# A change to a kernel

A Trainium2 kernel in raw Bass. Each change is traced through the code before it is run; then its result is given, and at the end why.

## The inputs

From the reference program:

~~~python
kernel_name = 'mk_seq_postln_d1_jaxref_r8_88e634'
~~~

The reference program's inputs, by name, type and shape:

~~~text
L0_attn_hidden_states: float32 [4, 512, 256]
L0_attn_Wq: float32 [256, 256]
L0_attn_Wk: float32 [256, 256]
L0_attn_Wv: float32 [256, 256]
L0_attn_Wb: float32 [256, 8]
L0_attn_conv_q: float32 [256, 4]
L0_attn_conv_k: float32 [256, 4]
L0_attn_conv_v: float32 [256, 4]
L0_attn_norm_w: float32 [32]
L0_attn_Wo: float32 [256, 256]
L0_ffn_Wr: float32 [256, 8]
L0_ffn_Wg: float32 [8, 256, 176]
L0_ffn_Wu: float32 [8, 256, 176]
L0_ffn_Wd: float32 [8, 176, 256]
~~~

## The kernel

This version passes the check below. Parts that the changes do not touch are left out, as marked.

~~~python
from contextlib import ExitStack
import concourse.bass as bass
from concourse import mybir
F32 = mybir.dt.float32
F32R = mybir.dt.float32r
F16 = mybir.dt.float16
I32 = mybir.dt.int32
ALU = mybir.AluOpType
ACT = mybir.ActivationFunctionType
AX = mybir.AxisListType
P = 128
B, T, D = 4, 512, 256
H, DH, TAPS = 8, 32, 4
HG, HL = 2, 4
C = 32
NC = T // C
G = HG * NC
KT = D // P
TT = T // P
E, I, TOP = 8, 176, 2
F = E * I
FT = F // P
BANK = 512
L2_EPS, RMS_EPS, LN_EPS = 1e-6, 1e-5, 1e-5
V_FLOOR = 1e-6
MAGIC = float(0x5F3759DF)
HT_CHUNKS = [(0, 4), (4, 8), (8, FT)]
NHT = len(HT_CHUNKS)
STEPS = TT * E + 5
DVE_PREPARE, DVE_MIX, DVE_EXPERTS = 14, 153, 25
def wide(ap):
    return ap.bitcast(F32)
def blocks(ap):
    return ap.rearrange("p (g i) -> p g i", i=C)
def along(ap, n):
    return ap.unsqueeze(2).broadcast_to((ap.shape[0], ap.shape[1], n))
def build(nc, x, wq, wk, wv, wb, cq, ck, cv, norm_w, wo, wr, wg, wu, wd, out):
    ctx = ExitStack()
    FIRST, LAST = 0, B - 1
    def sb(name, shape, dt=F32):
        return ctx.enter_context(nc.sbuf_tensor(name, shape, dt))
    def sem(name):
        return ctx.enter_context(nc.semaphore(name))
    with ctx:
# ... lines 45 to 55 left out
        before = sb("before", [P, E, E])
# ... lines 57 to 64 left out
        R = sb("R", [P, G, 2 * C])
        A = sb("A", [P, C * C])
        X = sb("X", [P, C * C])
        beta, nbeta, th = sb("beta", [P, G]), sb("nbeta", [P, G]), sb("th", [P, G])
        ss, rs, rt = (sb(n, [P, 3 * G + HG]) for n in ("ss", "rs", "rt"))
        ri = sb("ri", [P, 3 * G + HG], I32)
        v_sum, v_beta, o_eps = sb("v_sum", [P, HG]), sb("v_beta", [P, G]), sb("o_eps", [P, HG])
        v_row, v_all = th, sb("v_all", [P, 1])
        x2 = sb("x2", [P, TT, D])
        stats, mv = sb("stats", [P, TT, 6]), sb("mv", [P, TT, 2])
        x2T_hi, x2T_lo = (sb(f"x2T_{s}", [P, KT, T], F32R) for s in ("hi", "lo"))
        cw = sb("cw", [P, TT, E])
        sg = sb("sg", [P, 2, I])
        h = sb("h", [P, F])
        hT_hi, hT_lo = (sb(f"hT_{s}", [P, 2, 4, P], F32R) for s in ("hi", "lo"))
        stats2, mv2 = sb("stats2", [P, TT, 6]), sb("mv2", [P, TT, 2])
        va2, rs2, rt2 = sb("va2", [P, TT]), sb("rs2", [P, TT]), sb("rt2", [P, TT])
        ri2 = sb("ri2", [P, TT], I32)
        xin = y[:, 0, :].rearrange("p (t n) -> p t n", t=TT)
        sq = y[:].rearrange("p j n -> p (j n)")
        btr = y[:, 2, 0:T]
        xres = y[:, 2, :].rearrange("p (t n) -> p t n", t=TT)
        v_scale = rs[:, 2 * G:2 * G + HG]
        so, ro, to, io = (a[:, 2 * G + HG:] for a in (ss, rs, rt, ri))
# ... lines 89 to 92 left out
        Y = zb[:, 0:256]
# ... lines 94 to 102 left out
        on, sqo = big[:, 0:G * C], big[:, G * C:2 * G * C]
        x1 = xres
        WU_h = R[:].rearrange("p g n -> p (g n)").bitcast(F16).rearrange("p (s g n) -> p s g n", s=2, n=2 * C)
        rhs_h = [a.bitcast(F16).rearrange("p (g n) -> p g n", n=2 * C) for a in (A[:], zb[:])]
        S_h = A[:].bitcast(F16).rearrange("p (s r c n) -> p s r c n", s=2, r=HG, c=NC)
        of_hi, of_lo = (w[:].rearrange("p k t -> p (k t)") for w in (xT_hi, xT_lo))
        yout = x2
        wb_wide = A[:, 0:KT * P].rearrange("p (k n) -> p k n", k=KT)
        def pieces():
            for e in range(E):
                yield gu_hi[:, :, e, :], gu_lo[:, :, e, :], (wg[e], wu[e]), KT
            for f in range(0, FT, 2):
                n = min(2, FT - f)
                yield wd_hi[:, f:f + n, :], wd_lo[:, f:f + n, :], wd.rearrange("e i n -> (e i) n")[f * P:(f + n) * P, :], n
        PIECES = list(pieces())
        slots = [h[:, k * KT * 2 * I:(k + 1) * KT * 2 * I] for k in range(2)]
        def slot(j):
            hi = PIECES[j][0]
            n = hi.shape[1] * hi.shape[2]
            return slots[j % 2][:, 0:n].rearrange("p (t n) -> p t n", t=hi.shape[1])
        def loaded(j):
            return 16 * sum(2 if i < E else 1 for i in range(j % 2, j + 1, 2))
        BETWEEN = [range(0, 2), range(2, 6), range(6, 10), range(10, 14)]
        def earlier(b, k):
            return not isinstance(b, int) or b >= k
        TRANSPOSE_AT = {4: (0, 0), 7: (0, 1), 1: (1, 2)}
        EARLY = 2
        DOWN_AT = {6: (0, 0), 1: (1, 1), 3: (1, 2)}
        def due(table, n):
            t, e = divmod(n, E)
            if e in table and 0 <= t - table[e][0] < TT:
                return t - table[e][0], table[e][1]
            return None
        pa = ctx.enter_context(nc.psum_tensor("pa", [P, 4, BANK], F32))
        pg = [ctx.enter_context(nc.psum_tensor(f"pg{i}", [P, BANK], F32)) for i in range(2)]
        ph = ctx.enter_context(nc.psum_tensor("ph", [P, BANK], F32))
        py = ctx.enter_context(nc.psum_tensor("py", [P, BANK], F32))
# ... lines 140 to 142 left out
        names = """ld_x ld_res ld_small ld_w ld_slot0 ld_slot1 st_out
# ... lines 144 to 148 left out
            M_hi M_lo bdM_low Q_hi Q_lo bdQe_low
            bdP_done inv_done mul_done TT_done bdT_done mm2_done wu_done mm4_done m_done n_done
            mm3_done qe_done pu_done mt_done bdM_done qet_done bdQe_done s_done rec_done o_ready
            otok_done sqo_done ro_done on_done of_done of_hi_done of_lo_done wo_ready x1_done pm_done down_done x2_done
            x2T_ready x2T_hi_done x2T_lo_done lg_ready lm_done exp_done cw_done
            gu_ready silu2_done h_done hT_ready hT_hi_done hT_lo_done y1_done out_ok
            setup roots_done quarter_done y_top_done pool_y_done pool_x_done dve_0 dve_p dve_a dve_m pool_a""".split()
        s = {n: sem(n) for n in names}
        PROJECT_AT = {1: 0, 2: 1, 3: 2, 4: 3, 5: 4, 6: 5, 8: 6}
        BETA_AT = 2
        CONVOLVE_AT = {3 + n: (2 * n, 2 * n + 1) for n in range(9)}
        EXPERT_AT = {c: 22 + c - 8 for c in range(8, NC - 1)}
        SHARE = 2
        TAIL = 29
        A3, X3 = (m[:].rearrange("p (i j) -> p i j", j=C) for m in (A, X))
        pool_prod = y[:, 1:3, :].rearrange("p j n -> p (j n)")
        x_top_prod = halves[0][:].rearrange("p s n -> p (s n)").bitcast(F32)
        S, Q = C // 2, C // 4
        def Y3(k, size):
            return Y[:, k * size * size:(k + 1) * size * size].rearrange("p (i j) -> p i j", j=size)
        def cube(buffer, at, rows, columns, depth):
            return buffer[:, at:at + rows * columns * depth].rearrange("p (i c j) -> p i c j", c=columns, j=depth)
        def multiply(eng, out4, left, right):
            k4 = out4.shape
            return eng.tensor_tensor(out4, left.unsqueeze(2).broadcast_to(k4), right.rearrange("p j c -> p c j").unsqueeze(1).broadcast_to(k4), ALU.mult)
        def y_cubes(buffer):
            return cube(buffer, 0, Q, Q, S), cube(buffer, Q * Q * S, Q, Q, Q)
        def y_products(eng, buffer, r0):
            left, right = y_cubes(buffer)
            rows = slice(S + r0, S + r0 + Q)
            return (multiply(eng, left, A3[:, rows, 0:S], X3[:, 0:S, 0:Q]),
                    multiply(eng, right, A3[:, rows, Q:S], X3[:, Q:S, Q:S]))
        def bank_of(n):
            return 1 + (n + 2) % 3
        def steps(step, first, last):
            if step:
                for n in range(first, last):
                    step(n)
# ... lines 187 to 189 left out
        def _(sp):
            def load_x(b):
                if b is not FIRST:
                    sp.wait_ge(s["rs_done"], b)
                sp.dma_start(xin[:], x[bass.ds(b, 1), :, :].rearrange("o (t p) n -> p (o t) n", p=P)).then_inc(s["ld_x"], 16)
# ... lines 195 to 200 left out
            def store(b):
                sp.wait_ge(s["out_ok"], (b + 1))
                sp.dma_start(out[bass.ds(b, 1), :, :].rearrange("o (t p) n -> p (o t) n", p=P), yout[:]).then_inc(s["st_out"], 16)
            load_x(0)
            stage = big[:, 0:3 * KT * D].rearrange("p (t w n) -> p t w n", t=KT, w=3)
# ... lines 206 to 236 left out
        def scale_v(eng, b):
            eng.wait_ge(s["rs_done"], b + 1)
            eng.tensor_tensor(R[:, :, C:2 * C], blocks(tok[:, 2, :]), along(v_beta[:], C), ALU.mult).then_inc(s["norm_done"], 1)
# ... lines 240 to 247 left out
            def three(dst, a_hi, a_lo, b_hi, b_lo, first, last):
                pe.matmul(dst, a_hi, b_hi, start=first, stop=False)
                pe.matmul(dst, a_hi, b_lo, start=False, stop=False)
                return pe.matmul(dst, a_lo, b_hi, start=False, stop=last)
# ... lines 252 to 316 left out
            def recurrence(b, step, prepares):
                pe.wait_ge(s["bdM_done"], b + 1)
                pe.wait_ge(s["bdM_low"], b + 1)
                for c in range(1, NC - 1):
                    pe.wait_ge(s["s_done"], (NC - 1) * b + c)
                    for hg in range(HG):
                        at = (c % 2) * HG * C + hg * C
                        last = three16(pa[:, 0, at:at + C], bd1, hg * NC + c, S_h[:, 0, hg, c, :], S_h[:, 1, hg, c, :])
                    last.then_inc(s["rec_done"], 1)
                    if prepares and c in PROJECT_AT:
                        projection(b + 1, PROJECT_AT[c])
                    if step and c in EXPERT_AT:
                        step(EXPERT_AT[c])
# ... lines 330 to 377 left out
            def experts(m, n):
                t, e = divmod(n, E)
                if t < TT:
                    if n >= 2:
                        pe.wait_ge(s["h_done"], TT * E * m + n - 1)
                    for k in range(KT):
                        a, c = (w[:, k, t * P:(t + 1) * P] for w in (x2T_hi, x2T_lo))
                        last = three(pg[e % 2][:, 0:2 * I], a, c, gu_hi[:, k, e, :], gu_lo[:, k, e, :], k == 0, k == KT - 1)
                    last.then_inc(s["gu_ready"], 1)
                if due(TRANSPOSE_AT, n):
                    transposes(m, *due(TRANSPOSE_AT, n))
                if due(DOWN_AT, n):
                    down(m, *due(DOWN_AT, n))
            def body(b, prepares, step):
                steps(step, EARLY, 20)
                solve(b, step, prepares)
                recurrence(b, step, prepares)
                outputs(b, prepares)
                steps(step, TAIL, STEPS)
                out_projection(b)
                x2_transposes(b)
                if prepares:
                    gram(b + 1)
                router(b)
                if b is FIRST:
                    pe.wait_ge(s["split_ok"], 2)
                steps(lambda n: experts(b, n), 0, EARLY)
# ... lines 405 to 417 left out
        def _(act):
# ... lines 419 to 423 left out
            def high(b, src, k, done):
                act.activation(halves[k][:, 0, :], src, ACT.Copy).then_inc(done, 1)
                act.wait_ge(done, b + 1)
            def x_split(b):
                for k in range(KT):
                    act.wait_ge(s["xT_ready"], KT * b + k + 1)
                    act.activation(xT_hi[:, k, :], pa[:, 1 + k, :], ACT.Copy).then_inc(s["xT_hi_done"], 1)
# ... lines 431 to 441 left out
            def square(b, j):
                act.wait_ge(s["tok_done"], 3 * b + j + 1)
                if j < 2:
                    act.activation(sq[:, j * 1024:(j + 1) * 1024], tok[:, j, :], ACT.Square).then_inc(s["sq_done"], 1)
                else:
                    for hg in range(HG):
                        v = y[:, 2, hg * T:(hg + 1) * T]
                        last = act.activation(v, v, ACT.Square, accum_out=v_sum[:, hg:hg + 1])
                    last.then_inc(s["sq_done"], 1)
            def silu(b, j):
                act.wait_ge(s["proj_free"], 7 * b + 1 + HG * (j + 1))
                act.activation(y[:, j, :], y[:, j, :], ACT.Silu).then_inc(s["silu_done"], 1)
# ... lines 454 to 459 left out
            def high_k_tokens(b):
                high(b, kn, 1, s["Kt_hi"])
            def spread_k_tokens(b):
                spread(bd2, halves[1], s["bdKt_done"])
                act.activation(R_h[:, 0, :, :], R[:], ACT.Copy).then_inc(s["R_hi"], 1)
            def take_p(b):
                act.wait_ge(s["A_done"], b + 1)
                act.activation(blocks(pt), pa64[:, :, C:2 * C], ACT.Copy).then_inc(s["pt_done"], 1)
            def high_p(b):
                act.wait_ge(s["bdKt_low"], b + 1)
                act.wait_ge(s["pm_done"], b + 1)
                high(b, pt, 1, s["P_hi"])
# ... lines 472 to 496 left out
            def normalise_o(b):
                act.wait_ge(s["otok_done"], HG * (b + 1))
                act.activation(sqo, otok, ACT.Square).then_inc(s["sqo_done"], 1)
            def take_of(b):
                act.wait_ge(s["of_done"], b + 1)
                act.activation(of_hi, of, ACT.Copy).then_inc(s["of_hi_done"], 1)
# ... lines 503 to 508 left out
            def exponential(b):
                act.wait_ge(s["lm_done"], b + 1)
                act.activation(pr[:], lg[:], ACT.Exp).then_inc(s["exp_done"], 1)
            def experts(m, n):
                t, e = divmod(n, E)
                if t < TT:
                    if n >= 2:
                        act.wait_ge(s["h_done"], TT * E * m + n - 1)
                    act.wait_ge(s["gu_ready"], TT * E * m + n + 1)
                    act.activation(sg[:, e % 2, :], pg[e % 2][:, 0:I], ACT.Silu).then_inc(s["silu2_done"], 1)
                if due(TRANSPOSE_AT, n):
                    t, j = due(TRANSPOSE_AT, n)
                    f0, f1 = HT_CHUNKS[j]
                    k = NHT * t + j
                    if k >= 2:
                        act.wait_ge(s["down_done"], NHT * TT * m + k - 1)
                    act.wait_ge(s["hT_ready"], NHT * TT * m + k + 1)
                    act.activation(hT_hi[:, k % 2, 0:f1 - f0, :], ph[:, 0:(f1 - f0) * P].rearrange("p (f n) -> p f n", n=P), ACT.Copy).then_inc(s["hT_hi_done"], 1)
            def blocks_of_beta(ap):
                return ap[:].rearrange("p (r c) -> p r c", r=HG)
            act.wait_ge(s["zero_ok"], 1)
            def high_parts(part):
                for j in BETWEEN[part]:
                    act.wait_ge(s[f"ld_slot{j % 2}"], loaded(j))
                    act.activation(PIECES[j][0], slot(j), ACT.Copy).then_inc(s["mul_done"], 1)
            def body(b, prepares, step):
                steps(step, EARLY, 6)
                high_p(b)
                steps(step, 6, 18)
                if step is None:
                    high_parts(1)
                    high_parts(2)
                take_solved(b, step, prepares)
                if prepares:
                    taps_and_silu(b + 1)
                steps(step, 22, 26)
                if prepares:
                    silu(b + 1, 2)
                steps(step, 26, TAIL)
                if prepares:
                    square(b + 1, 0)
                    square(b + 1, 1)
                steps(step, TAIL, TAIL + 1)
                if prepares:
                    square(b + 1, 2)
                steps(step, TAIL + 1, TAIL + 2)
                normalise_o(b)
                steps(step, TAIL + 2, 33)
                take_of(b)
                if step is None:
                    high_parts(3)
                steps(step, 33, STEPS)
                if prepares:
                    spread_k(b + 1)
                    high_k_tokens(b + 1)
                x2_split(b)
                if prepares:
                    take_p(b + 1)
                exponential(b)
                if prepares:
                    spread_k_tokens(b + 1)
                steps(lambda n: experts(b, n), 0, EARLY)
# ... lines 571 to 587 left out
        def _(pool):
            def low(b, src, k, before, done):
                pool.wait_ge(before, b + 1)
                pool.tensor_tensor(halves[k][:, 1, :], src, halves[k][:, 0, :], ALU.subtract).then_inc(done, 1)
            def low_starts(b):
                low(b, knf, 0, s["K_hi"], s["K_lo"])
                pool.wait_ge(s["rhs_hi"], b + 1)
                pool.tensor_tensor(rhs_h[1], rhs1, rhs_h[0], ALU.subtract).then_inc(s["rhs_lo"], 1)
                low(b, kn, 1, s["Kt_hi"], s["Kt_lo"])
                pool.wait_ge(s["R_hi"], b + 1)
                pool.tensor_tensor(R_h[:, 1, :, :], R[:], R_h[:, 0, :, :], ALU.subtract).then_inc(s["R_lo"], 1)
            def mask_p(b):
                pool.wait_ge(s["pt_done"], b + 1)
                pool.tensor_tensor(blocks(pt), blocks(pt), causal[:].unsqueeze(1).broadcast_to((P, G, C)), ALU.mult).then_inc(s["pm_done"], 1)
                low(b, pt, 1, s["P_hi"], s["P_lo"])
            def invert(b):
# ... lines 604 to 608 left out
            def low_later(b):
                low(b, Mt, 0, s["M_hi"], s["M_lo"])
                low(b, QeT, 1, s["Q_hi"], s["Q_lo"])
            def normalise_o(b):
                pool.wait_ge(s["roots_done"], b + 2)
                pool.tensor_tensor(blocks(on), blocks(otok), along(ro, C), ALU.mult).then_inc(s["on_done"], 1)
            def low_of(b):
                pool.wait_ge(s["of_hi_done"], b + 1)
                pool.tensor_tensor(of_lo, of, wide(of_hi), ALU.subtract).then_inc(s["of_lo_done"], 1)
            own = [0]
            def settled(ins):
                own[0] += 1
                ins.then_inc(s["pool_a"], 1)
                pool.wait_ge(s["pool_a"], own[0])
# ... lines 623 to 635 left out
            def low_parts(part):
                for j in BETWEEN[part]:
                    pool.wait_ge(s["mul_done"], j + 1)
                    pool.tensor_tensor(PIECES[j][1], slot(j), wide(PIECES[j][0]), ALU.subtract).then_inc(s["stage_free"], 1)
            def body(b, prepares, first=False):
                mask_p(b)
                if first:
                    low_parts(1)
                invert(b)
                if first:
                    low_parts(2)
                low_later(b)
                normalise_o(b)
                if prepares:
                    scale_v(pool, b + 1)
                low_of(b)
                if prepares:
                    normalise(pool, b + 1)
                if first:
                    low_parts(3)
                if prepares:
                    low_starts(b + 1)
# ... lines 658 to 664 left out
        def _(dve):
            class Own:
                def __init__(self, semaphore, per_batch):
                    self.sem, self.per, self.n, self.b = semaphore, per_batch, 0, 0
                def begin(self, b, n=0):
                    self.b, self.n = b, n
                def __call__(self, ins):
                    self.n += 1
                    ins.then_inc(self.sem, 1)
                    return self.n
                def wait(self, k=None):
                    dve.wait_ge(self.sem, self.per * self.b + (self.n if k is None else k))
            own_p, own, own_m = Own(s["dve_p"], DVE_PREPARE), Own(s["dve_a"], DVE_MIX), Own(s["dve_m"], DVE_EXPERTS)
            def rsqrt(o, a, i, t, r, done=None):
                o(dve.tensor_scalar(i, a.bitcast(I32), 1, None, ALU.logical_shift_right))
                o.wait()
                o(dve.tensor_scalar(i, i, -1.0, MAGIC, ALU.mult, ALU.add))
                guess = i.bitcast(F32)
                for step in range(3):
                    o.wait()
                    o(dve.scalar_tensor_tensor(t, guess, -0.5, guess, ALU.mult, ALU.mult))
                    o.wait()
                    o(dve.tensor_tensor(t, t, a, ALU.mult))
                    o.wait()
                    ins = dve.scalar_tensor_tensor(r, t, 1.5, guess, ALU.add, ALU.mult)
                    if step == 2 and done:
                        ins.then_inc(done, 1)
                        return
                    o(ins)
                    guess = r
                o.wait()
            def moments(o, st, m, var):
                o(dve.tensor_tensor(m[:, :, 0], st[:, :, 1], st[:, :, 4], ALU.add))
                o(dve.tensor_tensor(m[:, :, 1], st[:, :, 1], st[:, :, 4], ALU.subtract))
                o(dve.tensor_tensor(var, st[:, :, 2], st[:, :, 5], ALU.add))
                o.wait()
                o(dve.tensor_scalar(var, var, 1.0 / D, LN_EPS, ALU.mult, ALU.add))
                o(dve.scalar_tensor_tensor(m[:, :, 1], m[:, :, 1], 0.25, m[:, :, 1], ALU.mult, ALU.mult))
                o(dve.tensor_scalar(m[:, :, 0], m[:, :, 0], 0.5, None, ALU.mult))
                o.wait()
                o(dve.tensor_tensor(var, var, m[:, :, 1], ALU.add))
                o.wait()
            def spread_low(b, dst, k, before, done):
                dve.wait_ge(before, b + 1)
                spread_blocks(dst, k, 1, 0, done)
            def spread_blocks(dst, k, part, first, done=None):
                for q in range(first, HL):
                    rows = slice(q * C, q * C + C)
                    last = dve.tensor_copy(dst[rows, part, :, q, :], blocks(halves[k][rows, part, :]))
                if done:
                    last.then_inc(done, 1)
            def x_split(b):
                own_p.begin(b)
                for k in range(KT):
                    dve.wait_ge(s["xT_hi_done"], KT * b + k + 1)
                    dve.tensor_tensor(xT_lo[:, k, :], pa[:, 1 + k, :], wide(xT_hi[:, k, :]), ALU.subtract).then_inc(s["xT_lo_done"], 1)
            def take_beta(b):
                dve.wait_ge(s["proj_ready"], 7 * b + 1)
                dve.transpose(btr, pa[:, bank_of(0), :]).then_inc(s["proj_free"], 1)
            def convolve(b, part):
                n, tap = divmod(part, TAPS - 1)
                (j, hg), shift = divmod(n, HG), tap + 1
                if tap == 0:
                    dve.wait_ge(s["tap_done"], 6 * b + n + 1)
                else:
                    own_p.wait()
                at = y[:, j, hg * T + shift:(hg + 1) * T]
                ins = dve.scalar_tensor_tensor(at, pa[:, bank_of(n + 1), 0:T - shift], taps[:, j, hg, TAPS - 1 - shift:TAPS - shift], at, ALU.mult, ALU.add)
                if shift == TAPS - 1:
                    ins.then_inc(s["proj_free"], 1)
                else:
                    own_p(ins)
                if n == 2 * HG - 1 and shift == TAPS - 1:
                    dve.wait_ge(s["th_done"], b + 1)
                    own_p(dve.tensor_scalar(beta[:], th[:], 0.5, 0.5, ALU.mult, ALU.add))
                    own_p(dve.tensor_scalar(nbeta[:], th[:], -0.5, -0.5, ALU.mult, ALU.add))
# ... lines 741 to 754 left out
            def scales(b):
                dve.wait_ge(s["roots_done"], b + 1)
                dve.tensor_tensor(v_beta[:].rearrange("p (r c) -> p r c", r=HG), beta[:].rearrange("p (r c) -> p r c", r=HG), along(v_scale, NC), ALU.mult)
                dve.tensor_scalar(rs[:, G:2 * G], rs[:, G:2 * G], float(DH) ** -0.5, None, ALU.mult).then_inc(s["rs_done"], 1)
            def to_tokens(b, j):
                dve.wait_ge(s["silu_done"], 3 * b + j + 1)
                dve.transpose(tok[:, j, :], y[:, j, :]).then_inc(s["tok_done"], 1)
            def k_to_channels(b):
                dve.wait_ge(s["norm_done"], 4 * b + 2)
                dve.transpose(knf, kn).then_inc(s["knf_done"], 1)
            def to_channels(b):
                dve.wait_ge(s["norm_done"], 4 * b + 3)
                dve.transpose(rhs1[:, :, 0:C], R[:, :, 0:C]).then_inc(s["rhs1_done"], 1)
                dve.wait_ge(s["norm_done"], 4 * (b + 1))
                dve.transpose(rhs1[:, :, C:2 * C], blocks(qn)).then_inc(s["rhs1_done"], 1)
            def take_a(b):
                dve.wait_ge(s["mm1_done"], b + 1)
                dve.transpose(A[:].rearrange("p (i j) -> p i j", j=C), pa64[:, :, 0:C].rearrange("p g i -> p i g")).then_inc(s["A_done"], 1)
            def invert(b, step):
# ... lines 774 to 800 left out
                YS = Y3(0, S)
                def sum_y(buffer, r0):
                    left, right = y_cubes(buffer)
                    own(dve.tensor_reduce(YS[:, r0:r0 + Q, 0:Q], left, AX.X, ALU.add))
                    return dve.tensor_reduce(YS[:, r0:r0 + Q, Q:S], right, AX.X, ALU.add)
# ... lines 806 to 834 left out
            def take_m(b, step):
                dve.wait_ge(s["T_hi"], b + 1)
                dve.tensor_tensor(halves[0][:, 1, :], TTr, halves[0][:, 0, :], ALU.subtract).then_inc(s["T_lo"], 1)
                spread_blocks(bd1, 0, 0, SHARE)
                spread_low(b, bd1, 0, s["T_lo"], s["bdT_low"])
                steps(step, 18, 20)
                for r in range(4):
                    dve.wait_ge(s["wu_done"], 4 * b + r + 1)
                    gs = slice(8 * r, 8 * r + 8)
                    dve.tensor_tensor(WU_h[:, 1, gs, :], pa64[:, gs, :], WU_h[:, 0, gs, :], ALU.subtract).then_inc(s["wl_done"], 1)
                for r in range(4):
                    dve.wait_ge(s["mm4_done"], 4 * b + r + 1)
                    gs = slice(8 * r, 8 * r + 8)
                    dve.tensor_tensor(blocks(Mx)[:, gs, :], pa64[:, gs, 0:C], eye[:].unsqueeze(1).broadcast_to((P, 8, C)), ALU.add).then_inc(s["m_done"], 1)
                spread_blocks(bd2, 1, 0, SHARE)
                spread_low(b, bd2, 1, s["P_lo"], s["bdP_low"])
                dve.wait_ge(s["m_done"], 4 * (b + 1))
                dve.transpose(Mt, Mx).then_inc(s["mt_done"], 1)
            def recurrence(b, step, prepares):
                for r in range(4):
                    dve.wait_ge(s["mm3_done"], 4 * b + r + 1)
                    gs = slice(8 * r, 8 * r + 8)
                    dve.tensor_tensor(blocks(Qe)[:, gs, :], pa64[:, gs, 0:C], blocks(qn)[:, gs, :], ALU.add).then_inc(s["qe_done"], 1)
                dve.wait_ge(s["qe_done"], 4 * (b + 1))
                dve.transpose(QeT, Qe).then_inc(s["qet_done"], 1)
                spread_low(b, bd1, 0, s["M_lo"], s["bdM_low"])
                steps(step, 20, 22)
                if prepares:
                    x_split(b + 1)
                N4 = Nst.rearrange("p (r c) n -> p r c n", r=HG)
                own(dve.memset(S_h[:, :, :, 0, :], 0.0))
                dve.wait_ge(s["n_done"], 4 * (b + 1))
                own.wait()
                for c in range(NC - 1):
                    if c == 0:
                        own(dve.tensor_copy(S_new[:], N4[:, :, 0, :]))
                        own(dve.tensor_copy(S_h[:, 0, :, 1, :], N4[:, :, 0, :]))
                    else:
                        dve.wait_ge(s["rec_done"], (NC - 2) * b + c)
                        at = (c % 2) * HG * C
                        product = pa[:, 0, at:at + HG * C].rearrange("p (r n) -> p r n", r=HG)
                        own(dve.tensor_tensor(S_h[:, 0, :, c + 1, :], product, N4[:, :, c, :], ALU.add))
                        own(dve.tensor_tensor(S_new[:], product, N4[:, :, c, :], ALU.add))
                    own.wait()
                    dve.tensor_tensor(S_h[:, 1, :, c + 1, :], S_new[:], S_h[:, 0, :, c + 1, :], ALU.subtract).then_inc(s["s_done"], 1)
                    if c == 1:
                        spread_low(b, bd2, 1, s["Q_lo"], s["bdQe_low"])
                    if prepares and c == BETA_AT:
                        take_beta(b + 1)
                    if prepares and c in CONVOLVE_AT:
                        for part in CONVOLVE_AT[c]:
                            convolve(b + 1, part)
                    if step and c in EXPERT_AT:
                        step(EXPERT_AT[c])
            def take_output(b):
                for hg in range(HG):
                    dve.wait_ge(s["o_ready"], HG * b + hg + 1)
                    dve.wait_ge(s["pu_done"], 4 * (b + 1))
                    gs = slice(hg * NC, (hg + 1) * NC)
                    dve.tensor_tensor(blocks(otok)[:, gs, :], pa[:, 2 + hg, :].rearrange("p (c n) -> p c n", n=C), PU[:, gs, :], ALU.add).then_inc(s["otok_done"], 1)
            def roots(b):
# ... lines 896 to 903 left out
            def o_to_channels(b):
                dve.wait_ge(s["on_done"], b + 1)
                dve.transpose(of, on).then_inc(s["of_done"], 1)
            def add_x(b):
                dve.wait_ge(s["ld_res"], 16 * (b + 1))
                for t in range(TT):
                    dve.wait_ge(s["wo_ready"], TT * b + t + 1)
                    ins = dve.tensor_tensor(x1[:, t, :], pa[:, t, 0:D], xres[:, t, :], ALU.add)
                    if t == TT - 1:
                        ins.then_inc(s["x1_done"], 1)
                    else:
                        own(ins)
            def layer_norm(b):
                own.wait()
                for t in range(TT):
                    if t == TT - 1:
                        dve.wait_ge(s["x1_done"], b + 1)
                    own(dve.bn_stats(stats[:, t, :], x1[:, t, :]))
                own.wait()
                moments(own, stats, mv, so[:, 0:TT])
                rsqrt(own, so[:, 0:TT], io[:, 0:TT], to[:, 0:TT], ro[:, 0:TT])
                if b is not FIRST:
                    dve.wait_ge(s["st_out"], 16 * b)
                for t in range(TT):
                    ins = dve.tensor_scalar(x2[:, t, :], x1[:, t, :], mv[:, t, 0:1], ro[:, t:t + 1], ALU.subtract, ALU.mult)
                ins.then_inc(s["x2_done"], 1)
            def x2_low(b):
                for k in range(KT):
                    dve.wait_ge(s["x2T_hi_done"], KT * b + k + 1)
                    dve.tensor_tensor(x2T_lo[:, k, :], px[k][:], wide(x2T_hi[:, k, :]), ALU.subtract).then_inc(s["x2T_lo_done"], 1)
            def shift_logits(b):
                logits = ph[:, 0:TT * E].rearrange("p (t e) -> p t e", e=E)
                k3 = (P, TT, E)
                dve.wait_ge(s["lg_ready"], b + 1)
                own(dve.tensor_reduce(row[:, 0, :], logits, AX.X, ALU.max))
                own.wait()
                dve.tensor_tensor(lg[:], logits, row[:, 0, :].unsqueeze(2).broadcast_to(k3), ALU.subtract).then_inc(s["lm_done"], 1)
            def route(b):
                k3, k4 = (P, TT, E), (P, TT, E, E)
                dve.wait_ge(s["exp_done"], b + 1)
                own(dve.tensor_reduce(row[:, 1, :], pr[:], AX.X, ALU.add))
                own.wait()
                own(dve.reciprocal(row[:, 2, :], row[:, 1, :]))
                own.wait()
                own(dve.tensor_tensor(pr[:], pr[:], row[:, 2, :].unsqueeze(2).broadcast_to(k3), ALU.mult))
                own.wait()
                mine, other = pr[:].unsqueeze(3).broadcast_to(k4), pr[:].unsqueeze(2).broadcast_to(k4)
                own(dve.tensor_tensor(pair, other, mine, ALU.is_gt))
                own(dve.tensor_tensor(tie, other, mine, ALU.is_equal))
                own.wait()
                own(dve.tensor_tensor(tie, tie, before[:].unsqueeze(1).broadcast_to(k4), ALU.mult))
                own.wait()
                own(dve.tensor_tensor(pair, pair, tie, ALU.add))
                own.wait()
                own(dve.tensor_reduce(rank[:], pair, AX.X, ALU.add))
                own.wait()
                own(dve.scalar_tensor_tensor(rank[:], rank[:], TOP - 0.5, pr[:], ALU.is_lt, ALU.mult))
                own.wait()
                own(dve.tensor_reduce(row[:, 1, :], rank[:], AX.X, ALU.add))
                own.wait()
                own(dve.reciprocal(row[:, 2, :], row[:, 1, :]))
                own.wait()
                dve.tensor_tensor(cw[:], rank[:], row[:, 2, :].unsqueeze(2).broadcast_to(k3), ALU.mult).then_inc(s["cw_done"], 1)
                assert b is LAST or own.n == DVE_MIX, own.n
            def experts(m, n):
                t, e = divmod(n, E)
                own_m.begin(m, 0 if n == 0 else own_m.n)
                if n == 0:
                    dve.wait_ge(s["cw_done"], m + 1)
                if t < TT:
                    if t:
                        dve.wait_ge(s["hT_ready"], NHT * (TT * m + t - 1) + min(((e + 1) * I - 1) // (4 * P) + 1, NHT))
                    dve.wait_ge(s["silu2_done"], TT * E * m + n + 1)
                    dve.scalar_tensor_tensor(h[:, e * I:(e + 1) * I], pg[e % 2][:, I:2 * I], cw[:, t, e:e + 1], sg[:, e % 2, :], ALU.mult, ALU.mult).then_inc(s["h_done"], 1)
                if due(TRANSPOSE_AT, n):
                    t, j = due(TRANSPOSE_AT, n)
                    f0, f1 = HT_CHUNKS[j]
                    k = NHT * t + j
                    dve.wait_ge(s["hT_hi_done"], NHT * TT * m + k + 1)
                    dve.tensor_tensor(hT_lo[:, k % 2, 0:f1 - f0, :], ph[:, 0:(f1 - f0) * P].rearrange("p (f n) -> p f n", n=P), wide(hT_hi[:, k % 2, 0:f1 - f0, :]), ALU.subtract).then_inc(s["hT_lo_done"], 1)
                if n % E == 4 and n > E:
                    t = n // E - 1
                    dve.wait_ge(s["down_done"], NHT * (TT * m + t + 1))
                    dve.tensor_tensor(yout[:, t, :], py[:, 0:D], x2[:, t, :], ALU.add).then_inc(s["y1_done"], 1)
                    dve.wait_ge(s["y1_done"], TT * m + t + 1)
                    own_m(dve.bn_stats(stats2[:, t, :], yout[:, t, :]))
                if n == STEPS - 1:
                    own_m.wait()
                    moments(own_m, stats2, mv2, va2[:])
                    rsqrt(own_m, va2[:], ri2[:], rt2[:], rs2[:])
                    for u in range(TT):
                        ins = dve.tensor_scalar(yout[:, u, :], yout[:, u, :], mv2[:, u, 0:1], rs2[:, u:u + 1], ALU.subtract, ALU.mult)
                        if u < TT - 1:
                            own_m(ins)
                    ins.then_inc(s["out_ok"], 1)
                    assert own_m.n == DVE_EXPERTS, own_m.n
            k0 = s["setup"]
            dve.wait_ge(s["const_ok"], 1)
            dve.tensor_reduce(eye[:], ident[:].rearrange("p (h i) -> p i h", i=C), AX.X, ALU.add)
            dve.wait_ge(s["ld_small"], 16 * 9)
            dve.wait_ge(s["ld_w"], 16 * 4)
            for k in range(KT):
# ... lines 1006 to 1009 left out
            dve.tensor_copy(wr_hi[:], wr_raw[:])
            dve.tensor_scalar(stage_o, stage_o, norm_col[:], None, ALU.mult).then_inc(k0, 1)
            dve.wait_ge(k0, 1)
            dve.tensor_copy(wo_hi[:], stage_o)
            dve.tensor_copy(wb_hi[:], wb_wide[:]).then_inc(k0, 1)
            dve.wait_ge(k0, 2)
            dve.tensor_tensor(w_lo[:], stage, wide(w_hi[:]), ALU.subtract)
            dve.tensor_tensor(wr_lo[:], wr_raw[:], wide(wr_hi[:]), ALU.subtract)
            dve.tensor_tensor(wo_lo[:], stage_o, wide(wo_hi[:]), ALU.subtract)
            dve.tensor_tensor(wb_lo[:], wb_wide[:], wide(wb_hi[:]), ALU.subtract).then_inc(s["split_ok"], 1)
            dve.wait_ge(s["split_ok"], 1)
            def body(b, prepares, step):
                place = iter(range(EARLY, 18))
                stage = iter(range(20))
                def within_inversion(size):
                    if size == 2 and next(stage) % 3:
                        return
                    n = next(place, None)
                    if step and n is not None:
                        step(n)
                invert(b, within_inversion)
                for n in place:
                    steps(step, n, n + 1)
                take_m(b, step)
                recurrence(b, step, prepares)
                if prepares:
                    dve.wait_ge(s["Q_lo"], b + 1)
                    for j in range(3):
                        to_tokens(b + 1, j)
                steps(step, TAIL, TAIL + 1)
                take_output(b)
                steps(step, TAIL + 1, TAIL + 2)
                if prepares:
                    sum_squares(own, b + 1)
                roots(b)
                if prepares:
                    scales(b + 1)
                steps(step, TAIL + 2, 33)
                o_to_channels(b)
                steps(step, 33, STEPS)
                if prepares:
                    k_to_channels(b + 1)
                add_x(b)
                if prepares:
                    to_channels(b + 1)
                layer_norm(b)
                if prepares:
                    spread_low(b + 1, bd1, 0, s["K_lo"], s["bdK_low"])
                x2_low(b)
                if prepares:
                    take_a(b + 1)
                shift_logits(b)
                if prepares:
                    spread_low(b + 1, bd2, 1, s["Kt_lo"], s["bdKt_low"])
                route(b)
                if step is None:
                    dve.wait_ge(s["stage_free"], len(PIECES))
                    dve.tensor_copy(rs2[:, 0:1], va2[:, 0:1]).then_inc(s["split_ok"], 1)
                steps(lambda n: experts(b, n), 0, EARLY)
            own_0 = Own(s["dve_0"], 0)
            dve.memset(ss[:], 1.0)
            dve.memset(va2[:], 0.0).then_inc(k0, 1)
            dve.wait_ge(k0, 3)
            x_split(0)
            take_beta(0)
            for part in range(3 * HG * (TAPS - 1)):
                convolve(0, part)
            for j in range(3):
                to_tokens(0, j)
            sum_squares(own_0, 0)
            own_0.wait()
            rsqrt(own_0, ss[:], ri[:], rt[:], rs[:], s["roots_done"])
            scales(0)
# ... lines 1083 to 1090 left out
            body(0, True, None)
            with dve.Fori(1, B - 1) as b:
                body(b, True, lambda n: experts(b - 1, n))
            body(B - 1, False, lambda n: experts(B - 2, n))
            for n in range(EARLY, STEPS):
                experts(B - 1, n)
NAMES = ["hidden_states", "Wq", "Wk", "Wv", "Wb", "conv_q", "conv_k", "conv_v", "norm_w", "Wo"]
_INS = [f"L0_attn_{n}" for n in NAMES] + [f"L0_ffn_{n}" for n in ("Wr", "Wg", "Wu", "Wd")]
def kernel(**inputs):
    import numpy as np
    import concourse.bacc as bacc
    from concourse.bass_utils import run_bass_kernel_spmd
    nc = bacc.Bacc("TRN2", target_bir_lowering=False, num_devices=1, dynamic_dma_scratch_size=1024)
    arrays, args = {}, []
    for name in _INS:
        a = np.ascontiguousarray(inputs[name])
        arrays[f"in_{name}"] = a
        args.append(nc.dram_tensor(f"in_{name}", a.shape, mybir.dt.from_np(a.dtype), kind="ExternalInput").ap())
    args.append(nc.dram_tensor("out_x", (B, T, D), F32, kind="ExternalOutput").ap())
    build(nc, *args)
    return run_bass_kernel_spmd(nc, [arrays], core_ids=[0]).results[0]["out_x"]
~~~

## The check

Each version is built for the chip and then run in the instruction-level simulator with its race detector on. The run must end, and the outputs must be finite and agree with the reference within bounds. A version can fail by a data race, a semaphore race, a deadlock, NaN or inf, wrong values, a read of memory that it has not written, or a refusal by the build. The simulator fills memory that was never written with NaN and refuses most reads of bytes that still belong to an earlier tile.

## Change 1, to the kernel above

~~~diff
--- before.py
+++ after.py
@@ -27,7 +27,7 @@
 HT_CHUNKS = [(0, 4), (4, 8), (8, FT)]
 NHT = len(HT_CHUNKS)
 STEPS = TT * E + 5
-DVE_PREPARE, DVE_MIX, DVE_EXPERTS = 14, 153, 25
+DVE_PREPARE, DVE_MIX = 14, 149
 def wide(ap):
     return ap.bitcast(F32)
 def blocks(ap):
@@ -71,15 +71,14 @@
         v_sum, v_beta, o_eps = sb("v_sum", [P, HG]), sb("v_beta", [P, G]), sb("o_eps", [P, HG])
         v_row, v_all = th, sb("v_all", [P, 1])
         x2 = sb("x2", [P, TT, D])
-        stats, mv = sb("stats", [P, TT, 6]), sb("mv", [P, TT, 2])
+        stats, mv = sb("stats", [P, 2 * TT, 6]), sb("mv", [P, 2 * TT, 2])
+        var, ln_r, ln_t = (sb(n, [P, 2 * TT]) for n in ("var", "ln_r", "ln_t"))
+        ln_i = sb("ln_i", [P, 2 * TT], I32)
         x2T_hi, x2T_lo = (sb(f"x2T_{s}", [P, KT, T], F32R) for s in ("hi", "lo"))
         cw = sb("cw", [P, TT, E])
         sg = sb("sg", [P, 2, I])
         h = sb("h", [P, F])
         hT_hi, hT_lo = (sb(f"hT_{s}", [P, 2, 4, P], F32R) for s in ("hi", "lo"))
-        stats2, mv2 = sb("stats2", [P, TT, 6]), sb("mv2", [P, TT, 2])
-        va2, rs2, rt2 = sb("va2", [P, TT]), sb("rs2", [P, TT]), sb("rt2", [P, TT])
-        ri2 = sb("ri2", [P, TT], I32)
         xin = y[:, 0, :].rearrange("p (t n) -> p t n", t=TT)
         sq = y[:].rearrange("p j n -> p (j n)")
         btr = y[:, 2, 0:T]
@@ -106,7 +105,8 @@
         rhs_h = [a.bitcast(F16).rearrange("p (g n) -> p g n", n=2 * C) for a in (A[:], zb[:])]
         S_h = A[:].bitcast(F16).rearrange("p (s r c n) -> p s r c n", s=2, r=HG, c=NC)
         of_hi, of_lo = (w[:].rearrange("p k t -> p (k t)") for w in (xT_hi, xT_lo))
-        yout = x2
+        y1 = x2
+        yout = y[:, 1, :].rearrange("p (t n) -> p t n", t=TT)
         wb_wide = A[:, 0:KT * P].rearrange("p (k n) -> p k n", k=KT)
         def pieces():
             for e in range(E):
@@ -152,13 +152,14 @@
             otok_done sqo_done ro_done on_done of_done of_hi_done of_lo_done wo_ready x1_done pm_done down_done x2_done
             x2T_ready x2T_hi_done x2T_lo_done lg_ready lm_done exp_done cw_done
             gu_ready silu2_done h_done hT_ready hT_hi_done hT_lo_done y1_done out_ok
-            setup roots_done quarter_done y_top_done pool_y_done pool_x_done dve_0 dve_p dve_a dve_m pool_a""".split()
+            setup roots_done quarter_done y_top_done pool_y_done pool_x_done dve_0 dve_p dve_a pool_a stats_done""".split()
         s = {n: sem(n) for n in names}
         PROJECT_AT = {1: 0, 2: 1, 3: 2, 4: 3, 5: 4, 6: 5, 8: 6}
         BETA_AT = 2
         CONVOLVE_AT = {3 + n: (2 * n, 2 * n + 1) for n in range(9)}
         EXPERT_AT = {c: 22 + c - 8 for c in range(8, NC - 1)}
         SHARE = 2
+        TO_TOKENS_AT = {12: 0, 13: 1}
         TAIL = 29
         A3, X3 = (m[:].rearrange("p (i j) -> p i j", j=C) for m in (A, X))
         pool_prod = y[:, 1:3, :].rearrange("p j n -> p (j n)")
@@ -544,11 +545,13 @@
                 steps(step, 22, 26)
                 if prepares:
                     silu(b + 1, 2)
-                steps(step, 26, TAIL)
+                steps(step, 26, 27)
                 if prepares:
                     square(b + 1, 0)
+                steps(step, 27, 28)
+                if prepares:
                     square(b + 1, 1)
-                steps(step, TAIL, TAIL + 1)
+                steps(step, 28, TAIL + 1)
                 if prepares:
                     square(b + 1, 2)
                 steps(step, TAIL + 1, TAIL + 2)
@@ -674,36 +677,49 @@
                     return self.n
                 def wait(self, k=None):
                     dve.wait_ge(self.sem, self.per * self.b + (self.n if k is None else k))
-            own_p, own, own_m = Own(s["dve_p"], DVE_PREPARE), Own(s["dve_a"], DVE_MIX), Own(s["dve_m"], DVE_EXPERTS)
+            own_p, own = Own(s["dve_p"], DVE_PREPARE), Own(s["dve_a"], DVE_MIX)
             def rsqrt(o, a, i, t, r, done=None):
+                root = (3.0 / 8.0) ** 0.5
+                y = i.bitcast(F32)
                 o(dve.tensor_scalar(i, a.bitcast(I32), 1, None, ALU.logical_shift_right))
                 o.wait()
                 o(dve.tensor_scalar(i, i, -1.0, MAGIC, ALU.mult, ALU.add))
-                guess = i.bitcast(F32)
-                for step in range(3):
+                o.wait()
+                o(dve.scalar_tensor_tensor(t, y, -0.5, y, ALU.mult, ALU.mult))
+                o.wait()
+                o(dve.tensor_tensor(t, t, a, ALU.mult))
+                o.wait()
+                o(dve.scalar_tensor_tensor(y, t, 1.5, y, ALU.add, ALU.mult))
+                o.wait()
+                o(dve.scalar_tensor_tensor(t, y, root, y, ALU.mult, ALU.mult))
+                o.wait()
+                o(dve.tensor_tensor(t, t, a, ALU.mult))
+                o.wait()
+                o(dve.scalar_tensor_tensor(t, t, -1.25 / root, t, ALU.add, ALU.mult))
+                o.wait()
+                ins = dve.scalar_tensor_tensor(r, t, 15.0 / 8.0, y, ALU.add, ALU.mult)
+                if done:
+                    ins.then_inc(done, 1)
+                else:
+                    o(ins)
                     o.wait()
-                    o(dve.scalar_tensor_tensor(t, guess, -0.5, guess, ALU.mult, ALU.mult))
-                    o.wait()
-                    o(dve.tensor_tensor(t, t, a, ALU.mult))
-                    o.wait()
-                    ins = dve.scalar_tensor_tensor(r, t, 1.5, guess, ALU.add, ALU.mult)
-                    if step == 2 and done:
-                        ins.then_inc(done, 1)
-                        return
-                    o(ins)
-                    guess = r
-                o.wait()
-            def moments(o, st, m, var):
+            def normalisers(o, rows):
+                st, m, v = stats[:, rows, :], mv[:, rows, :], var[:, rows]
                 o(dve.tensor_tensor(m[:, :, 0], st[:, :, 1], st[:, :, 4], ALU.add))
                 o(dve.tensor_tensor(m[:, :, 1], st[:, :, 1], st[:, :, 4], ALU.subtract))
-                o(dve.tensor_tensor(var, st[:, :, 2], st[:, :, 5], ALU.add))
-                o.wait()
-                o(dve.tensor_scalar(var, var, 1.0 / D, LN_EPS, ALU.mult, ALU.add))
+                o(dve.tensor_tensor(v, st[:, :, 2], st[:, :, 5], ALU.add))
+                o.wait()
+                o(dve.tensor_scalar(v, v, 1.0 / D, LN_EPS, ALU.mult, ALU.add))
                 o(dve.scalar_tensor_tensor(m[:, :, 1], m[:, :, 1], 0.25, m[:, :, 1], ALU.mult, ALU.mult))
                 o(dve.tensor_scalar(m[:, :, 0], m[:, :, 0], 0.5, None, ALU.mult))
                 o.wait()
-                o(dve.tensor_tensor(var, var, m[:, :, 1], ALU.add))
-                o.wait()
+                o(dve.tensor_tensor(v, v, m[:, :, 1], ALU.add))
+                o.wait()
+                rsqrt(o, v, ln_i[:, rows], ln_t[:, rows], ln_r[:, rows])
+            def write_output(m):
+                for t in range(TT):
+                    ins = dve.tensor_scalar(yout[:, t, :], y1[:, t, :], mv[:, t, 0:1], ln_r[:, t:t + 1], ALU.subtract, ALU.mult)
+                ins.then_inc(s["out_ok"], 1)
             def spread_low(b, dst, k, before, done):
                 dve.wait_ge(before, b + 1)
                 spread_blocks(dst, k, 1, 0, done)
@@ -886,6 +902,9 @@
                             convolve(b + 1, part)
                     if step and c in EXPERT_AT:
                         step(EXPERT_AT[c])
+                    if prepares and c in TO_TOKENS_AT:
+                        dve.wait_ge(s["Q_lo"], b + 1)
+                        to_tokens(b + 1, TO_TOKENS_AT[c])
             def take_output(b):
                 for hg in range(HG):
                     dve.wait_ge(s["o_ready"], HG * b + hg + 1)
@@ -913,25 +932,28 @@
                         ins.then_inc(s["x1_done"], 1)
                     else:
                         own(ins)
-            def layer_norm(b):
-                own.wait()
+            def layer_norm(b, with_output):
+                own.wait()
+                dve.wait_ge(s["x1_done"], b + 1)
                 for t in range(TT):
-                    if t == TT - 1:
-                        dve.wait_ge(s["x1_done"], b + 1)
-                    own(dve.bn_stats(stats[:, t, :], x1[:, t, :]))
-                own.wait()
-                moments(own, stats, mv, so[:, 0:TT])
-                rsqrt(own, so[:, 0:TT], io[:, 0:TT], to[:, 0:TT], ro[:, 0:TT])
-                if b is not FIRST:
-                    dve.wait_ge(s["st_out"], 16 * b)
+                    own(dve.bn_stats(stats[:, TT + t, :], x1[:, t, :]))
+                own.wait()
+                if with_output:
+                    dve.wait_ge(s["stats_done"], TT * b)
+                normalisers(own, slice(0 if with_output else TT, 2 * TT))
+                if with_output:
+                    write_output(b - 1)
+                    dve.wait_ge(s["out_ok"], b)
                 for t in range(TT):
-                    ins = dve.tensor_scalar(x2[:, t, :], x1[:, t, :], mv[:, t, 0:1], ro[:, t:t + 1], ALU.subtract, ALU.mult)
+                    ins = dve.tensor_scalar(x2[:, t, :], x1[:, t, :], mv[:, TT + t, 0:1], ln_r[:, TT + t:TT + t + 1], ALU.subtract, ALU.mult)
                 ins.then_inc(s["x2_done"], 1)
             def x2_low(b):
                 for k in range(KT):
                     dve.wait_ge(s["x2T_hi_done"], KT * b + k + 1)
                     dve.tensor_tensor(x2T_lo[:, k, :], px[k][:], wide(x2T_hi[:, k, :]), ALU.subtract).then_inc(s["x2T_lo_done"], 1)
             def shift_logits(b):
+                if b is not FIRST:
+                    dve.wait_ge(s["st_out"], 16 * b)
                 logits = ph[:, 0:TT * E].rearrange("p (t e) -> p t e", e=E)
                 k3 = (P, TT, E)
                 dve.wait_ge(s["lg_ready"], b + 1)
@@ -967,7 +989,6 @@
                 assert b is LAST or own.n == DVE_MIX, own.n
             def experts(m, n):
                 t, e = divmod(n, E)
-                own_m.begin(m, 0 if n == 0 else own_m.n)
                 if n == 0:
                     dve.wait_ge(s["cw_done"], m + 1)
                 if t < TT:
@@ -984,19 +1005,10 @@
                 if n % E == 4 and n > E:
                     t = n // E - 1
                     dve.wait_ge(s["down_done"], NHT * (TT * m + t + 1))
-                    dve.tensor_tensor(yout[:, t, :], py[:, 0:D], x2[:, t, :], ALU.add).then_inc(s["y1_done"], 1)
+                    dve.tensor_tensor(y1[:, t, :], py[:, 0:D], x2[:, t, :], ALU.add).then_inc(s["y1_done"], 1)
                     dve.wait_ge(s["y1_done"], TT * m + t + 1)
-                    own_m(dve.bn_stats(stats2[:, t, :], yout[:, t, :]))
-                if n == STEPS - 1:
-                    own_m.wait()
-                    moments(own_m, stats2, mv2, va2[:])
-                    rsqrt(own_m, va2[:], ri2[:], rt2[:], rs2[:])
-                    for u in range(TT):
-                        ins = dve.tensor_scalar(yout[:, u, :], yout[:, u, :], mv2[:, u, 0:1], rs2[:, u:u + 1], ALU.subtract, ALU.mult)
-                        if u < TT - 1:
-                            own_m(ins)
-                    ins.then_inc(s["out_ok"], 1)
-                    assert own_m.n == DVE_EXPERTS, own_m.n
+                    ins = dve.bn_stats(stats[:, t, :], y1[:, t, :])
+                    ins.then_inc(s["stats_done"], 1)
             k0 = s["setup"]
             dve.wait_ge(s["const_ok"], 1)
             dve.tensor_reduce(eye[:], ident[:].rearrange("p (h i) -> p i h", i=C), AX.X, ALU.add)
@@ -1033,9 +1045,7 @@
                 take_m(b, step)
                 recurrence(b, step, prepares)
                 if prepares:
-                    dve.wait_ge(s["Q_lo"], b + 1)
-                    for j in range(3):
-                        to_tokens(b + 1, j)
+                    to_tokens(b + 1, 2)
                 steps(step, TAIL, TAIL + 1)
                 take_output(b)
                 steps(step, TAIL + 1, TAIL + 2)
@@ -1052,7 +1062,7 @@
                 add_x(b)
                 if prepares:
                     to_channels(b + 1)
-                layer_norm(b)
+                layer_norm(b, step is not None)
                 if prepares:
                     spread_low(b + 1, bd1, 0, s["K_lo"], s["bdK_low"])
                 x2_low(b)
@@ -1064,11 +1074,10 @@
                 route(b)
                 if step is None:
                     dve.wait_ge(s["stage_free"], len(PIECES))
-                    dve.tensor_copy(rs2[:, 0:1], va2[:, 0:1]).then_inc(s["split_ok"], 1)
+                    dve.tensor_copy(v_all[:], ss[:, 0:1]).then_inc(s["split_ok"], 1)
                 steps(lambda n: experts(b, n), 0, EARLY)
             own_0 = Own(s["dve_0"], 0)
-            dve.memset(ss[:], 1.0)
-            dve.memset(va2[:], 0.0).then_inc(k0, 1)
+            dve.memset(ss[:], 1.0).then_inc(k0, 1)
             dve.wait_ge(k0, 3)
             x_split(0)
             take_beta(0)
@@ -1094,6 +1103,10 @@
             body(B - 1, False, lambda n: experts(B - 2, n))
             for n in range(EARLY, STEPS):
                 experts(B - 1, n)
+            dve.wait_ge(s["stats_done"], TT * B)
+            normalisers(own_0, slice(0, TT))
+            dve.wait_ge(s["cw_done"], B)
+            write_output(B - 1)
 NAMES = ["hidden_states", "Wq", "Wk", "Wv", "Wb", "conv_q", "conv_k", "conv_v", "norm_w", "Wo"]
 _INS = [f"L0_attn_{n}" for n in NAMES] + [f"L0_ffn_{n}" for n in ("Wr", "Wg", "Wu", "Wd")]
 def kernel(**inputs):
~~~

### Trace

1. Hunks, in order.
 - Constants: `DVE_EXPERTS` goes and `DVE_MIX` becomes 149.
 - Buffers: `stats`, `mv` get 8 rows; `var, ln_r, ln_t, ln_i` are new; `stats2, mv2, va2, rs2, rt2, ri2` go.
 - Views: `y1 = x2`; `yout` becomes `y[:, 1, :]`.
 - Semaphores: `dve_m` goes, `stats_done` comes; `TO_TOKENS_AT = {12: 0, 13: 1}` is new.
 - ScalarE: squares 0 and 1 move to after steps 26 and 27.
 - `rsqrt` is one Newton step plus one higher-order step; `moments` becomes `normalisers`; `write_output` is new.
 - VectorE: `to_tokens` 0 and 1 move into the recurrence; `layer_norm` normalises the previous batch's output too; the `st_out` wait moves to `shift_logits`.
 - `experts` ends at `bn_stats`; the setup memset, the split copy and an epilogue change.

2. `rsqrt` arithmetic. After the Newton step y, `t = root*y*y`, then `t*a` gives root*u with u = a*y². Next `(t - 1.25/root)*t` gives 0.375u² - 1.25u, since root² = 3/8. Last, `(t + 15/8)*y` is the third-order step. A seed error near 3.4% becomes about 1.8e-3, then about 2.5 times its cube, near 1e-8. Every dependent pair has `o.wait()` between. y lives in `i.bitcast(F32)`, written by the integer-seed instruction first. The values hold.

3. Does 149 match? Old `rsqrt` counted 2+9 = 11, or 10 with `done`. The new one counts 9, or 8 with `done`. `layer_norm` uses the first form (-2); the left-out `roots` counts -2 if it passes `done`, as `roots_done` in steady state suggests. 153-4 = 149. `normalisers` still counts 7 before the root, and `bn_stats` still 4. The number of rows does not alter the count, so body 0 (rows 4:8) agrees with the loop (rows 0:8).

4. Setup count. `k0` got 2 increments before, and `dve.memset(ss[:], 1.0).then_inc(k0, 1)` is the third, matching `wait_ge(k0, 3)`. `va2` has no printed reader left. `tensor_copy(v_all[:], ss[:, 0:1])` reads a written column and writes a [P,1] tile. Its column was last written before `roots`, whose waits lie many instructions back. `v_all`'s other users are left out.

5. Space. Old: 96+32+96+32+16*4 = 320 bytes. New: 192+64+3*32+32 = 384. Growth is 64 bytes, too small to matter by itself.

6. Row sharing in `stats`. For batch m, experts fill rows 0..3 at n = 12, 20, 28, 36, each incrementing `stats_done`. `layer_norm(b)` waits TT*b: 4 at b=1, 8 at b=2, 12 at b=3. Steps through 36 run before `add_x(b)` in VectorE order, so all are issued. Rows 4..7 come from `x1` and are closed by `own.wait()`. The epilogue waits 16, after experts of batch 3. Only one engine increments this semaphore, in order.

7. Does overwriting x2 harm the pending output? In `layer_norm(1)`: `write_output(0)` reads y1 (x2), `out_ok` becomes 1, `wait_ge(s["out_ok"], b)` with b=1 holds, then x2 is written. At b=3 the value is 3. The increment sits on the last of four in-order VectorE instructions, the form `x2_done` also relies on. `ln_r` and `mv[:, :, 0]` are settled by the waits inside `normalisers`.

8. Is `y[:, 1, :]` free at `write_output(b-1)`? Where a next batch is prepared, its earlier contents are the squares of batch b+1, written by `square(b + 1, 1)` and consumed by `sum_squares(own, b + 1)`, earlier on VectorE. `rs_done` and `k_to_channels` are behind it too. `xin` is y row 0, and `x1` is y row 2. Could left-out names such as `knf` lie in row 1? Their lines are not printed; no guess is made.

9. Who overwrites it while the store reads? `store(b-1)` starts at `out_ok` = b. `shift_logits(b)` waits `st_out` >= 16*b: 16, 32, 48. Later writers include `pool_prod = y[:, 1:3, :]` in inversion b+1 and the taps of batch b+2. The pool products use `X3`, which the VectorE `invert(b+1)` must produce after `route(b)`, hence after that wait. The exact Pool waits are left out, though the data dependence runs that way. ScalarE's `taps_and_silu` follows `take_solved`, later still. The final write to row 1 follows `shift_logits(3)`, so store 2 is over.

10. Could the later `out_ok` deadlock SP? Formerly `out_ok` for b-1 came at step 36, before `add_x(b)`; now it comes after `add_x(b)`, which waits `ld_res` >= 16*(b+1). SP issuing `store(b-1)` ahead of the residual load for b would block for ever. Row 2 is free once `sum_squares(b+1)` is done, i.e. before `scales(b+1)` and before step 33, so the load's natural place precedes the store. The SP body is left out, so this remains an unproved dependency.

11. Moved squares and transposes: a cycle? VectorE at c=12: `s_done` 13, step 26, then `to_tokens(b+1, 0)`. It needs `silu_done` for j=0, issued on ScalarE before `silu(b + 1, 2)`. That one needs the last `proj_free`, from convolve parts 16 and 17 at c=11. ScalarE then does step 26 (before square 0), so VectorE's step 26 has its `silu2_done`. Square 0 needs `tok_done` from c=12. ScalarE's step 27 needs PE's c=13 step, which needs `s_done` 13, given earlier at c=12. VectorE's step 27 at c=13 needs ScalarE's 27, which waits only on token 0. Square 1 follows c=13's transpose, then ScalarE's 28 serves VectorE's c=14. Square 2 waits for `to_tokens(b+1, 2)`, issued after the loop, and ScalarE's step 29 precedes it while VectorE's 29 follows. No cycle.

12. Are tok rows 0 and 1 free at c=12, 13? The old guard, `Q_lo` >= b+1, is repeated, and `spread_low` at c=1 already passed it. `N4` is read up to c=14, and formerly all transposes followed the loop. If `Nst` lay in row 0 or 1, c=13 and 14 would read new tokens. Its definition is left out. `PU` is read after the old transposes too, so it is not in these rows. Row 2 stays at the old place, which fits a choice that respects live rows.

13. Final batch. `normalisers(own_0, slice(0, TT))` continues `own_0` with per 0, so its waits count on from setup. `write_output(3)` lifts `out_ok` to 4, which `store(3)` awaits. The extra `cw_done` wait is already met.

14. Weighing. No printed line breaks. The riskiest access is the output in y row 1, closed by `wait_ge(s["st_out"], 16 * b)` in `shift_logits` ahead of the next inversion. Residual doubt lies in the unseen placement of `Nst` (wrong values) and the SP order (deadlock). The forecast is a pass.

Verdict before the run: it passes the check (chance of passing: 73 in 100).

### Result

The version passed the check.

## Why change 1 passed

A near version failed with a data race:

~~~text
RaceCondition: Single-core race (core 0)
WRITE(x2) without proper synchronization with prior op READ(x2) which is DVE instruction #608, but this WRITE is only synchronized with DVE instructions through #607.
Prior Instruction I-6297 : DVE TensorScalarPtr wait:S[dve_a]>=R[DVE_tmp_6294] out=[dt.float32@y_set+1024:[[3072, 128], [1, 256]]] in=[dt.float32@x2_set:[[1024, 128], [1, 256]], dt.float32@mv_set:[[16, 128], [1, 1]], dt.float32@ln_r_set:[[8, 128], [1, 1]]] op0=AluOpType.subtract reverse0=False op1=AluOpType.mult reverse1=False apply_transpose=False is_tensor_scalar_addr=False is_scalar_tensor_tensor=False is_tensor_tensor_scan=False negate_second_output=False 
[cut]
~~~

From that version to this one:

~~~diff
--- before.py
+++ after.py
@@ -944,4 +944,5 @@
                 if with_output:
                     write_output(b - 1)
+                    dve.wait_ge(s["out_ok"], b)
                 for t in range(TT):
                     ins = dve.tensor_scalar(x2[:, t, :], x1[:, t, :], mv[:, TT + t, 0:1], ln_r[:, TT + t:TT + t + 1], ALU.subtract, ALU.mult)
~~~

The change gives the output its own place, `yout = y[:, 1, :]`, while `y1 = x2` stays the input of the last normalisation. `layer_norm(b)` now runs `write_output(b - 1)`, whose four instructions read x2, and then writes x2 for batch b on the same VectorE queue. That write-after-read is where the near version broke.

`dve.wait_ge(s["out_ok"], b)` keeps it right. `out_ok` rises once per batch, on the last of the four readers, so value b means that batch b-1 has been read.

The near version differs by that one line. Its message says the x2 write is synchronised with DVE instructions only through #607, while the read is #608. The read, I-6297, takes x2, mv and ln_r and writes `y_set+1024`: row 1, tile 0, the first `write_output` instruction. The `dve_a` wait that it carries orders it after `normalisers`; nothing ordered the following writes after it.

The message shows it: the checker asks for a wait or an explicit drain between a read and a later overwrite even on one engine, here VectorE. As to wrong data, the Trainium skill measures missing waits on VectorE only for read-after-write, so harm on a chip from the near version is unclear (not run). Before the change the last VectorE readers of x2 worked in place and raised `dve_m` or, the last of them, `out_ok`; the store waited for `out_ok`, and the old `st_out` wait stood ahead of the x2 write.

The trace in hindsight. The forecast was right. Step 7 decided it: it asked about the x2 overwrite and closed it with the `out_ok` wait, with value 1 at b=1 and 3 at b=3, the very line that the near version lacks. The recounts hold: 9 and 8 for `rsqrt`, 149, 320 against 384 bytes, `stats_done` 4, 8, 12 and 16, `st_out` 16, 32, 48. Steps 8, 9, 10 and 12 rested in part on left-out lines: tenants of y row 1, Pool waits, the SP order, the place of `Nst`. The pass settles these under the checker. Step 14 ranked y row 1 as riskiest; the near run shows x2 at least as exposed.

To carry over. When a deferred normalisation reads a buffer just before the same engine refills it, check for a wait that covers the reads, or an explicit drain, between the two, since queue order did not satisfy the checker here.
